# A change to a kernel

A Trainium2 kernel in raw Bass. Each change is traced through the code before it is run; then its result is given, and at the end why.

## The inputs

From the reference program:

~~~python
kernel_name = 'mk_conv_seq_d4_conv_nchw512_r2_d4b286'
~~~

The reference program's inputs, by name, type and shape:

~~~text
x: float32 [1, 256, 32, 32]
L0_conv_w_qkv: float32 [384, 256]
L0_conv_w_proj: float32 [256, 128]
L0_conv_b_proj: float32 [256]
L0_conv_pos_bias: float32 [1, 8, 16, 16]
L0_conv_gamma: float32 [256]
L0_conv_beta: float32 [256]
L1_conv_gn_gamma: float32 [256]
L1_conv_gn_beta: float32 [256]
L1_conv_wq: float32 [256, 256]
L1_conv_bq: float32 [256]
L1_conv_wk: float32 [256, 256]
L1_conv_bk: float32 [256]
L1_conv_wv: float32 [256, 256]
L1_conv_bv: float32 [256]
L1_conv_wo: float32 [256, 256]
L1_conv_bo: float32 [256]
L2_conv_gamma: float32 [256]
L2_conv_beta: float32 [256]
L2_conv_w_qkv: float32 [768, 256]
L2_conv_b_qkv: float32 [768]
L2_conv_w_proj: float32 [256, 256]
L2_conv_b_proj: float32 [256]
L3_conv_Wq: float32 [128, 256]
L3_conv_bq: float32 [128]
L3_conv_Wk: float32 [128, 256]
L3_conv_bk: float32 [128]
L3_conv_Wv: float32 [256, 256]
L3_conv_bv: float32 [256]
L3_conv_Ws: float32 [32, 256]
L3_conv_bs: float32 [32]
L3_conv_We: float32 [32, 256]
L3_conv_be: float32 [32]
~~~

## The kernel

This version passes the check below. Parts that the changes do not touch are left out, as marked.

~~~python
from contextlib import ExitStack
import concourse.bass as bass
from concourse import mybir
F32 = mybir.dt.float32
F32R = mybir.dt.float32r
ALU = mybir.AluOpType
ACT = mybir.ActivationFunctionType
AX = mybir.AxisListType
P = 128
C = 256
KC = C // P
N = 1024
HALF = 512
NH = 8
TILES = N // P
DP = 32
LEAD = (16, 12, 12)
LAG = 2
STEPS = NH * TILES
E_BUFS = 4
LAYERS = 3
HEAD_DIM = (16, 32, 32)
POS_ROWS = 4
SPLIT_ROWS = tuple(3 * d + (POS_ROWS if d == 16 else 0) for d in HEAD_DIM)
SHIFT_ROW = P - 2
RING = 3
REC_PARTS = 8
NORM_GROUP = 8
EPS_LN = 1e-5
EPS_GN = (None, 1e5, 1e-5)
L3_DIM = 32
# ... lines 32 to 34 left out
RES = 16
W_COLS = (3 * 128 + C, 4 * C, 4 * C)
def attention_chain(nc, x, w0, w1, w2, w3, pos_bias, cols, row3, out):
    ctx = ExitStack()
    with ctx:
        def sb(name, shape, dt=F32):
            return ctx.enter_context(nc.sbuf_tensor(name, shape, dt))
        def sem(name):
            return ctx.enter_context(nc.semaphore(name))
        X = sb("X", [P, KC, N])
        XN = sb("XN", [P, KC, N])
        q_full = sb("q_full", [P, 4, HALF])
# ... lines 47 to 52 left out
        V = sb("V", [P, TILES, NH * DP])
        E = sb("E", [P, E_BUFS, N])
        ones = sb("ones", [P, P])
        att = sb("att", [P, KC, N])
        pv_sb = sb("pv_sb", [P, 2, HALF])
        den_sb = sb("den_sb", [P, 2, HALF])
        rec_sb = sb("rec_sb", [P, HALF])
        W = [sb(f"W{l}", [P, KC, W_COLS[l]]) for l in range(LAYERS)]
# ... lines 61 to 70 left out
        sums_sb = sb("sums_sb", [P, HALF])
# ... lines 72 to 82 left out
        gate = sb("gate", [P, 4, TILES])
        energy = sb("energy", [P, KC, L3_DIM])
        fold = sb("fold", [P, L3_DIM])
        G_sb = sb("G_sb", [P, 3 * L3_DIM])
        esum = sb("esum", [P, 3, KC])
        pos_v = E[0:NH, 1, 0:HALF].rearrange("p (y x) -> p y x", x=RES)
        pos_t = E[0:NH, 1, HALF:N].rearrange("p (y x) -> p y x", x=RES)
        pos_in = E[0:NH, 3, 0:RES * RES].rearrange("p (y x) -> p y x", x=RES)
        pos = att[0:NH, 0, :]
        XT = E[:, :, :].rearrange("p a n -> p (a n)")[:, 0:TILES * (C + 1)].rearrange("p (t c) -> p t c", t=TILES)
        QK = V
        QK_prod = pv_sb[:, :, :].rearrange("p a (t d) -> p (a t) d", d=P)
        QS = att[:, 0, 0:TILES * L3_DIM].rearrange("p (t d) -> p t d", t=TILES)
        Ke = att[L3_DIM:2 * L3_DIM, 1, :]
        G_parts = den_sb[:, 0, 0:C + 1]
        soft = rec_sb[:, 0:KC * L3_STACK].rearrange("p (c r d) -> p c r d", c=KC, r=3)
        ke_stack = q_stack[0:L3_STACK, 0, :]
        at_stack = q_stack[0:L3_STACK, 1, 0:C]
        S = ctx.enter_context(nc.psum_tensor("S", [P, 2 * RING, HALF], F32))
        B = S[:, 0:RING, :]
        A = S[:, RING:2 * RING, :]
        PV = ctx.enter_context(nc.psum_tensor("PV", [P, HALF], F32))
        M = ctx.enter_context(nc.psum_tensor("M", [P, HALF], F32))
        B_PROJ, GAM, BET = [(0, 1), (12, 13), (24, 25)], [(2, 3), (14, 15), (26, 27)], [(4, 5), (16, 17), (28, 29)]
        BQ, BK, BV = [None, (6, 7), (18, 19)], [None, (8, 9), (20, 21)], [None, (10, 11), (22, 23)]
        BE = 30
# ... lines 109 to 118 left out
        split_ready = sem("split_ready")
        stack_dma = [sem(f"stack_dma{h}") for h in range(NH)]
        a_done, a_used = sem("a_done"), sem("a_used")
        negmax_ready, rows_done, rows_used = sem("negmax_ready"), sem("rows_done"), sem("rows_used")
        shift_dma = [sem(f"shift_dma{i}") for i in range(2)]
        b_done, e_ready, pv_done, pv_used = sem("b_done"), sem("e_ready"), sem("pv_done"), sem("pv_used")
        sums_ready, gathered = sem("sums_ready"), sem("gathered")
        rec_ready, att_ready, att_tail = sem("rec_ready"), sem("att_ready"), sem("att_tail")
        out_done, x_ready = sem("out_done"), sem("x_ready")
        stats_in, stat_ready, stat_done = sem("stats_in"), sem("stat_ready"), sem("stat_done")
        sd_ready = sem("sd_ready")
# ... lines 130 to 139 left out
        UNITS = [[("q", 0, 0), ("q", 0, 1), ("k", 0, 0), ("k", 0, 1), ("v", 0, 4), ("v", 4, 4)]]
# ... lines 141 to 144 left out
        QK0 = [sum(sum(x[0] != "v" for x in u) for u in UNITS[:l]) for l in range(LAYERS)]
        def qk_index(l, n):
            return QK0[l] + sum(x[0] != "v" for x in UNITS[l][:n])
        LATE = [{}] + 2 * [{2: 8, 4: 9, 6: 10, 8: 11}]
        STACK_DMAS = 6
        def stack_count(l):
            return 16 * STACK_DMAS * (l + 1)
        REC_LAYER = 3 * REC_PARTS + 3
        def rec_count(l, h):
            return l * REC_LAYER + (REC_PARTS * (h // 2 + 1) if h < 6 else 3 * REC_PARTS + (1 if h == 6 else 3))
        def score_unit(i):
            return i // (2 * TILES), i // 2 % TILES, i % 2
        ROWS_STEP = (2, 4, 4)
        p0 = SPLIT_ROWS[0] - POS_ROWS
        QKS_BANK, XT_BANK = (0, 2), (4, 5)
        KE_BANK = (1, 3)
        FINAL = (0, 2, 4, 5)
        UNIT_ORDER = (0, 2, 1, 3)
        QUARTER = HALF // 2
        block = ctx.enter_context(nc.Block())
        def head_source(l, h):
            return (0, 16 * h) if l == 0 else (h // 4, DP * (h % 4))
        def load_stack(eng, l, h, operands="qk"):
            c, p = head_source(l, h)
            rows = HEAD_DIM[l]
            for name in operands:
                stack, parts = (q_stack, (qH, qH, qL)) if name == "q" else (k_stack, (kH, kL, kH))
                for blk, src in enumerate(parts):
                    eng.dma_start(stack[rows * blk:rows * (blk + 1), h, :].bitcast(F32),
                                  src[p:p + rows, c, :].bitcast(F32)).then_inc(stack_dma[h], 16)
        @block.sync
        def _(sp):
            sp.dma_start(W[0][:, :, 0:2 * P], w0[:, :, 0:2 * P]).then_inc(w_in[0], 16)
            for half in range(2):
                sp.dma_start(X[:, :, HALF * half:HALF * (half + 1)],
                             x[:, :, HALF * half:HALF * (half + 1)].rearrange("c p n -> p c n")).then_inc(x_in[half], 16)
            sp.dma_start(W[0][:, :, 2 * P:], w0[:, :, 2 * P:]).then_inc(w_v, 16)
            sp.dma_start(W[1][:, :, :], w1).then_inc(w_in[1], 16)
            sp.dma_start(W[2][:, :, :], w2).then_inc(w_in[2], 16)
            sp.dma_start(W3[:, :, :], w3).then_inc(w_in[3], 16)
            sp.dma_start(bias3[:, :], row3.to_broadcast([P, L3_COLS])).then_inc(row_in, 16)
            for part, src in enumerate((posH, posL)):
                sp.wait_ge(pos_ready, part + 1)
                if part == 0:
                    sp.wait_ge(stacks_clear, 3)
                for dst, r in ((q_stack, p0 + 2 + part), (k_stack, p0 + part)):
                    sp.dma_start(dst[r:r + 1, :, :].bitcast(F32), src[:, :].bitcast(F32)).then_inc(pos_rows, 16)
            def shift_rows(l, h):
                n = l * NH + h
                sp.wait_ge(rows_used, 2 * (n + 1))
                for r, src in ((0, mH), (1, mL)):
                    row = SHIFT_ROW + r
                    sp.dma_start(q_stack[row:row + 1, h, :].bitcast(F32)
                                 .rearrange("o (t c) -> o t c", t=TILES),
                                 src[:, n % 2, :].bitcast(F32)).then_inc(shift_dma[n % 2], 16)
            for l in range(LAYERS):
                if l:
                    sp.wait_ge(b_done, 2 * STEPS * l)
                for part, name in enumerate("qk"):
                    sp.wait_ge(split_ready, QK0[l] + 2 * (part + 1))
                    load_stack(sp, l, 0, name)
                load_stack(sp, l, 1)
                for h in range(NH):
                    if h + 2 == 4 and l:
                        sp.wait_ge(split_ready, QK0[l] + 8)
                    if h + 2 < NH:
                        load_stack(sp, l, h + 2)
                    shift_rows(l, h)
            for n in range(4):
                sp.wait_ge(fin_act if n % 2 else fin_dve, n // 2 + 1)
                sp.dma_start(out[n // 2, :, HALF * (n % 2):HALF * (n % 2 + 1)],
                             XN[:, n // 2, HALF * (n % 2):HALF * (n % 2 + 1)]).then_inc(out_dma, 16)
            sp.wait_ge(out_dma, 64)
        @block.gpsimd
        def _(pool):
# ... lines 220 to 222 left out
            pool.memset(ident[:, :], 0.0).then_inc(pool_chain, 1)
            pool.memset(group_avg[:, :], 1.0 / NORM_GROUP).then_inc(pool_chain, 1)
            pool.memset(chan_avg[:, :], 1.0 / C).then_inc(const_set, 1)
            pool.memset(gather[:, :], 0.0).then_inc(pool_chain, 1)
            pool.memset(eps[:, 0:1], EPS_LN).then_inc(const_set, 1)
            pool.memset(eps[:, 1:2], EPS_GN[1]).then_inc(const_set, 1)
            pool.memset(eps[:, 2:3], EPS_GN[2]).then_inc(const_set, 1)
            pool.wait_ge(pool_chain, 3)
            pool.affine_select(out=ident[:, :], in_=ident[:, :], compare_op=ALU.not_equal, fill=1.0, base=0,
                               pattern=[[-1, P]], channel_multiplier=1).then_inc(const_set, 1)
            for par in range(2):
# ... lines 234 to 238 left out
                if par == 0:
                    pool.wait_ge(pool_chain, 5)
            pool.memset(spare[:, 0:1], 0.0).then_inc(const_set, 1)
            ga = group_avg[:, :].rearrange("p (g j) -> p g j", j=NORM_GROUP)
            pool.affine_select(out=ga, in_=ga, compare_op=ALU.is_ge, fill=0.0, base=0,
                               pattern=[[-NORM_GROUP, P // NORM_GROUP], [0, NORM_GROUP]],
                               channel_multiplier=1).then_inc(pool_chain, 1)
            pool.wait_ge(pool_chain, 8)
            pool.affine_select(out=ga, in_=ga, compare_op=ALU.is_ge, fill=0.0, base=NORM_GROUP - 1,
                               pattern=[[NORM_GROUP, P // NORM_GROUP], [0, NORM_GROUP]],
                               channel_multiplier=-1).then_inc(const_set, 1)
            pool.memset(V[:, :, :], 1.0).then_inc(v_ones, 1)
            pool.wait_ge(stacks_clear, 3)
            for dst, r in ((q_stack, p0), (k_stack, p0 + 2), (k_stack, SHIFT_ROW)):
                pool.dma_start(dst[r:r + 2, :, :].bitcast(F32), ones[:, :]).then_inc(one_rows_in, 16)
            for l in range(LAYERS):
                for unit in LATE[l].values():
                    kind, c, half = UNITS[l][unit]
                    if kind == "v":
                        continue
                    i, cols_ = qk_index(l, unit), slice(HALF * half, HALF * (half + 1))
                    pool.wait_ge(proj_used, UNIT0[l] + unit + 1)
                    pool.wait_ge(split_ready, i)
                    pool.tensor_tensor((qL if kind == "q" else kL)[:, c, cols_], q_full[:, i % 4, :],
                                       (qH if kind == "q" else kH)[:, c, cols_].bitcast(F32),
                                       ALU.subtract).then_inc(split_ready, 1)
                for h in range(NH):
                    n = l * NH + h
                    r = 64 * (h % 2)
                    last = h == NH - 1
                    if last:
                        pool.wait_ge(pv_used, 2 * (n + 1))
                        pool.wait_ge(rec_ready, rec_count(l, h) - 1)
                    else:
                        pool.wait_ge(rec_ready, rec_count(l, h))
                    if h == 0 and l:
                        pool.wait_ge(out_done, 4 * l)
                    wide = QUARTER if last else HALF
                    for half in range(2):
                        src = slice(r + DP * half, r + DP * half + DP)
                        pool.tensor_tensor(att[DP * (h % 4):DP * (h % 4) + DP, h // 4, HALF * half:HALF * half + wide],
                                           pv_sb[src, h // 2 % 2, 0:wide], rec_sb[src, 0:wide], ALU.mult).then_inc(att_ready, 1)
        @block.scalar
        def _(act):
            act.dma_start(col[:, :], cols).then_inc(cols_in, 16)
            act.wait_ge(ones_set, 1)
            act.activation(q_stack[:, NH // 2:NH, :], ones[:, 0:1].to_broadcast([P, NH // 2 * N]).rearrange("p (h n) -> p h n", n=N),
                           ACT.Copy, scale=0.0).then_inc(stacks_clear, 1)
            chain = [0]
            def link(ins):
                chain[0] += 1
                ins.then_inc(act_chain, 1)
                act.wait_ge(act_chain, chain[0])
            def project_out(l, n):
                kind, c, half = UNITS[l][n]
                u = UNIT0[l] + n
                act.wait_ge(proj_done, u + 1)
                if kind == "v":
                    t, tiles = c, half
                    if l == 0:
                        act.activation(V[:, t:t + tiles, :].rearrange("p t (h d) -> p t h d", d=DP)[:, :, :, 0:16],
                                       B[:, u % RING, :].rearrange("p (t h d) -> p t h d", t=tiles, d=16),
                                       ACT.Copy).then_inc(proj_used, 1)
                    else:
                        act.activation(V[:, t:t + tiles, :], B[:, u % RING, :].rearrange("p (t d) -> p t d", t=tiles),
                                       ACT.Copy).then_inc(proj_used, 1)
                    return
                i = qk_index(l, n)
                high = (qH if kind == "q" else kH)[:, c, HALF * half:HALF * (half + 1)]
                scale = float(HEAD_DIM[l]) ** -0.5 if kind == "q" else 1.0
                bias = 0.0
                if l:
                    bias = qbias[:, c:c + 1] if kind == "q" else col[:, BK[l][c]:BK[l][c] + 1]
                if i >= 4:
                    act.wait_ge(split_ready, i - 3)
                late = n in LATE[l].values()
                first = act.activation(q_full[:, i % 4, :], B[:, u % RING, :], ACT.Identity, bias=bias, scale=scale)
                if late:
                    first.then_inc(full_late, 1)
                    act.activation(high, B[:, u % RING, :], ACT.Identity, bias=bias, scale=scale).then_inc(proj_used, 1)
                else:
                    first.then_inc(proj_used, 1)
            def probabilities(l, i):
                h, t, half = score_unit(i)
                g, v = l * STEPS + i // 2, 2 * l * STEPS + i
                if g >= E_BUFS and half == 0:
                    act.wait_ge(pv_done, g + 1 - E_BUFS)
                act.wait_ge(b_done, v + 1)
                act.activation(E[:, g % E_BUFS, HALF * half:HALF * (half + 1)], B[:, v % RING, :],
                               ACT.Exp).then_inc(e_ready, 1)
            def sums_out(h):
                act.wait_ge(pv_done, TILES * (h + 1))
                if h:
                    act.wait_ge(gathered, h)
                act.activation(sums_sb[:, :], PV[:, :], ACT.Copy).then_inc(sums_ready, 1)
            def pv_out(l, h):
                n = l * NH + h
                r = 64 * (h % 2)
                if l:
                    act.wait_ge(pv_done, TILES * (n + 1))
                else:
                    act.wait_ge(gathered, h + 1)
                bank = PV if l else M
                if n >= 4:
                    before = (l, h - 4) if h >= 4 else (l - 1, h + NH - 4)
                    act.wait_ge(rec_ready, rec_count(*before))
                    act.wait_ge(att_ready, 2 * (n - 3))
                if l and h == 3:
                    act.wait_ge(att_tail, 2 * l)
                slot = h // 2 % 2
                if h < NH - 1:
                    act.activation(den_sb[r:r + 64, slot, :], bank[64:128, :], ACT.Copy).then_inc(pv_used, 1)
                act.activation(pv_sb[r:r + 64, slot, :], bank[0:64, :], ACT.Copy).then_inc(pv_used, 1 if h < NH - 1 else 2)
            for l in range(LAYERS):
                if l == 1:
                    for i, u in enumerate(UNIT_ORDER):
                        cs = slice(HALF * (u % 2), HALF * (u % 2 + 1))
                        act.wait_ge(ln_in, i + 1)
                        act.activation(XN[:, u // 2, cs], att[:, u // 2, cs], ACT.Square).then_inc(sq_ready, 1)
                    act.wait_ge(ln_done, 3)
                    act.activation(rstd8[:, 0, :], M[:, 8:8 + TILES], ACT.Sqrt, bias=eps[:, 0:1]).then_inc(sd_ready, 1)
# ... lines 360 to 372 left out
                        act.wait_ge(v_ones, 1)
                    project_out(l, n)
                for s in range(0, STEPS, 2):
                    if s % TILES == 0 and s:
                        if l:
                            pv_out(l, s // TILES - 1)
                        else:
                            sums_out(s // TILES - 1)
                    for i in range(2 * s, 2 * s + 4):
                        probabilities(l, i)
                    if l == 0 and s % TILES == 4 and s > TILES:
                        pv_out(l, s // TILES - 1)
                if l == 0:
                    sums_out(NH - 1)
                pv_out(l, NH - 1)
                if l < 2:
                    if l == 0:
                        act.wait_ge(const_set, 7)
                    else:
                        act.wait_ge(eps_read, 2)
                    act.activation(spare[:, 0:1], eps[:, 0:1], ACT.Sqrt).then_inc(eps_read, 1)
            act.activation(XT[:, :, C:C + 1], ones[:, 0:TILES].rearrange("p (t o) -> p t o", o=1), ACT.Copy).then_inc(xt_used, 1)
            for t in range(TILES):
                act.wait_ge(xt_done, t + 1)
                act.activation(XT[:, t, 0:C], S[:, XT_BANK[t % 2], 0:C], ACT.Copy).then_inc(xt_used, 1)
            act.wait_ge(gate_sums, TILES)
            act.activation(gate[:, 1, :], gate[:, 0, :], ACT.Exp, scale=-1.0 / 128).then_inc(gate_exp, 1)
            def key_out(half):
                cs = slice(HALF * half, HALF * (half + 1))
                act.wait_ge(ke_done, half + 1)
                act.activation(Ke[:, cs], S[L3_DIM:2 * L3_DIM, KE_BANK[half], :], ACT.Identity,
                               bias=col[L3_DIM:2 * L3_DIM, BE:BE + 1]).then_inc(ke_used, 1)
                act.activation(ke_stack[:, cs], S[0:L3_STACK, KE_BANK[half], :], ACT.Identity,
                               bias=col[0:L3_STACK, BE:BE + 1]).then_inc(ke_used, 1)
# ... lines 407 to 412 left out
            for u in (1, 3):
                act.wait_ge(vo_done, u + 1)
                act.activation(XN[:, u // 2, HALF:N], S[:, FINAL[u], :], ACT.Copy).then_inc(fin_act, 1)
        @block.vector
        def _(dve):
            chain = [0]
            def link(ins):
                chain[0] += 1
                ins.then_inc(dve_chain, 1)
                dve.wait_ge(dve_chain, chain[0])
# ... lines 423 to 445 left out
            def split(l, n):
                kind, c, half = UNITS[l][n]
                i = qk_index(l, n)
                cols_ = slice(HALF * half, HALF * (half + 1))
                dve.wait_ge(proj_used, UNIT0[l] + n + 1)
                if n not in LATE[l].values():
                    dve.tensor_copy((qH if kind == "q" else kH)[:, c, cols_], q_full[:, i % 4, :]).then_inc(high_ready, 1)
                    dve.wait_ge(high_ready, 4 * l + n + 1)
                dve.tensor_tensor((qL if kind == "q" else kL)[:, c, cols_], q_full[:, i % 4, :],
                                  (qH if kind == "q" else kH)[:, c, cols_].bitcast(F32),
                                  ALU.subtract).then_inc(split_ready, 1)
            def maxima(l, i):
                h, t, half = score_unit(i)
                n, u = l * NH + h, 2 * l * STEPS + i
                dve.wait_ge(a_done, u + 1)
                if t == 0 and half == 0 and n >= 2:
                    dve.wait_ge(negmax_ready, n - 1)
                dve.tensor_reduce(max16[:, n % 2, half * TILES + t:half * TILES + t + 1],
                                  A[:, u % RING, :], AX.X, ALU.max, negate=True).then_inc(a_used, 1)
                if t == TILES - 1 and half == 1:
                    dve.wait_ge(a_used, u + 1)
                    if n >= 2:
                        dve.wait_ge(rows_done, n - 1)
                    dve.tensor_tensor(negmax[:, n % 2, :], max16[:, n % 2, 0:TILES],
                                      max16[:, n % 2, TILES:2 * TILES], ALU.min).then_inc(negmax_ready, 1)
            def max_rows(l, h):
                n = l * NH + h
                dve.wait_ge(rows_done, n + 1)
                if n >= 2:
                    dve.wait_ge(shift_dma[n % 2], 32 * (n // 2))
                dve.tensor_copy(mH[:, n % 2, :], M[0:TILES, 0:P]).then_inc(rows_used, 1)
                dve.wait_ge(rows_used, 2 * n + 1)
                dve.tensor_tensor(mL[:, n % 2, :], M[0:TILES, 0:P], mH[:, n % 2, :].bitcast(F32),
                                  ALU.subtract).then_inc(rows_used, 1)
            def reciprocals(l, pair, part):
                n = l * NH + 2 * pair
                if part == 0:
                    dve.wait_ge(pv_used, 2 * (n + 2))
                    dve.wait_ge(att_ready, 2 * n)
                    if l and pair == 0:
                        dve.wait_ge(att_tail, 2 * l)
                cs = slice(HALF // REC_PARTS * part, HALF // REC_PARTS * (part + 1))
                dve.reciprocal(rec_sb[:, cs], den_sb[:, pair % 2, cs]).then_inc(rec_ready, 1)
            def last_heads(l):
                n = l * NH + NH - 2
                dve.wait_ge(pv_used, 2 * (n + 1))
                dve.wait_ge(att_ready, 2 * (n - 1))
                dve.reciprocal(rec_sb[0:64, :], den_sb[0:64, 1, :]).then_inc(rec_ready, 1)
                if l:
                    dve.wait_ge(pv_done, STEPS * (l + 1))
                else:
                    dve.wait_ge(gathered, NH)
                dve.wait_ge(att_ready, 2 * n)
                for part in range(2):
                    cs = slice(QUARTER * part, QUARTER * (part + 1))
                    dve.reciprocal(rec_sb[64:128, cs], (PV if l else M)[64:128, cs]).then_inc(rec_ready, 1)
                dve.wait_ge(pv_used, 2 * (n + 2))
                dve.wait_ge(rec_ready, REC_LAYER * (l + 1))
                for half in range(2):
                    src = slice(64 + DP * half, 64 + DP * half + DP)
                    dve.tensor_tensor(att[P - DP:P, KC - 1, HALF * half + QUARTER:HALF * (half + 1)],
                                      pv_sb[src, 1, QUARTER:HALF], rec_sb[src, QUARTER:HALF],
                                      ALU.mult).then_inc(att_tail, 1)
            def group_norm(l):
                g = gsmall
                dve.tensor_scalar(qbias[:, :], col[:, BQ[l][0]:BQ[l][1] + 1], float(HEAD_DIM[l]) ** -0.5, None,
                                  ALU.mult).then_inc(qbias_set, 1)
                dve.wait_ge(qbias_set, l)
                dve.wait_ge(stats_in, 4 * l)
# ... lines 515 to 519 left out
                link(dve.tensor_tensor(g[:, 2, :], g[:, 1, :], g[:, 1, :], ALU.mult))
                dve.tensor_tensor(g[:, 3, :], g[:, 2, :], mv[:, :, 1], ALU.add).then_inc(stat_ready, 1)
                dve.wait_ge(sd_ready, l + 1)
                link(dve.reciprocal(g[:, 5, :], g[:, 4, :]))
# ... lines 524 to 526 left out
                for u in UNIT_ORDER:
                    c, cs = u // 2, slice(HALF * (u % 2), HALF * (u % 2 + 1))
                    dve.tensor_scalar(XN[:, c, cs], X[:, c, cs], g[:, 5, c:c + 1], g[:, 6, c:c + 1],
                                      ALU.mult, ALU.add).then_inc(xn_ready, 1)
            def unit_stats(u):
                dve.bn_stats(stats[:, u // 2, u % 2, :],
                             X[:, u // 2, HALF * (u % 2):HALF * (u % 2 + 1)]).then_inc(stats_in, 1)
            for l in range(LAYERS):
# ... lines 535 to 546 left out
                for s in range(0, STEPS, 2):
                    if l == 0 and s % TILES == ROWS_STEP[l] and s // TILES + 1 < NH:
                        max_rows(l, s // TILES + 1)
                    for i in range(2 * (s + LEAD[l]), min(2 * (s + LEAD[l]) + 4, 2 * STEPS)):
                        maxima(l, i)
                    if l and s % TILES == ROWS_STEP[l] and s // TILES + 1 < NH:
                        max_rows(l, s // TILES + 1)
                    for s1 in (s, s + 1):
                        after = s1 - LAG - (5 if l == 0 else 1)
                        pair, part = after // (2 * TILES) - 1, after % (2 * TILES)
                        if 0 <= pair and part < REC_PARTS:
                            reciprocals(l, pair, part)
# ... lines 559 to 564 left out
                for i, u in enumerate(UNIT_ORDER):
                    c, half = u // 2, u % 2
                    cs = slice(HALF * half, HALF * (half + 1))
                    dve.wait_ge(out_done, 4 * l + i + 1)
                    dve.scalar_tensor_tensor(out=X[:, c, cs], in0=S[:, u, :], scalar=obias[:, c:c + 1],
                                             in1=X[:, c, cs], op0=ALU.add, op1=ALU.add).then_inc(x_ready, 1)
                    if l == 1 and i:
                        dve.wait_ge(x_ready, 4 * l + i)
# ... lines 573 to 576 left out
                if l == 0:
                    for i, u in enumerate(UNIT_ORDER):
                        c, half = u // 2, u % 2
                        cs = slice(HALF * half, HALF * (half + 1))
                        dve.wait_ge(ln_done, half + 1)
                        dve.tensor_tensor(att[:, c, cs], X[:, c, cs], S[:, 4 + half, :], ALU.subtract).then_inc(ln_in, 1)
                    dve.wait_ge(sd_ready, 1)
                    dve.reciprocal(rstd8[:, 1, :], rstd8[:, 0, :]).then_inc(rstd_ready, 1)
                    dve.wait_ge(ln_in, 4)
                    for i, u in enumerate(UNIT_ORDER):
# ... lines 587 to 616 left out
            def key_low(half):
                cs = slice(HALF * half, HALF * (half + 1))
                mid = slice(L3_DIM, 2 * L3_DIM)
                dve.wait_ge(ke_used, 2 * (half + 1))
                dve.tensor_tensor(ke_stack[mid, cs], Ke[:, cs], ke_stack[mid, cs].bitcast(F32),
                                  ALU.subtract).then_inc(ke_ready, 1)
# ... lines 623 to 645 left out
        def _(pe):
            def keep_warm(n):
                for _ in range(n):
                    pe.matmul(PV[:, 0:P], ones[:, :], ones[:, :], start=True, stop=True)
            def projection(l, n, chunks=range(KC)):
# ... lines 651 to 670 left out
                if KC - 1 in chunks:
                    mm.then_inc(proj_done, 1)
            def scores_for_max(l, i):
                h, t, half = score_unit(i)
                u = 2 * l * STEPS + i
                if t == 0 and half == 0:
                    pe.wait_ge(stack_dma[h], stack_count(l))
                if u >= RING:
                    pe.wait_ge(a_used, u - RING + 1)
                pe.matmul(A[:, u % RING, :], q_stack[0:SHIFT_ROW, h, P * t:P * (t + 1)],
                          k_stack[0:SHIFT_ROW, h, HALF * half:HALF * (half + 1)],
                          start=True, stop=True).then_inc(a_done, 1)
            def transpose_max(l, h):
                n = l * NH + h
                pe.wait_ge(negmax_ready, n + 1)
                if n:
                    pe.wait_ge(rows_used, 2 * n)
                if l == 0 and h >= 3:
                    pe.wait_ge(pv_used, 2 * (h - 2))
                pe.transpose(M[0:TILES, 0:P], negmax[:, n % 2, :], ident[:, :]).then_inc(rows_done, 1)
            def scores(l, i):
                h, t, half = score_unit(i)
                v = 2 * l * STEPS + i
                if t == 0 and half == 0:
                    n = l * NH + h
                    pe.wait_ge(shift_dma[n % 2], 32 * (n // 2 + 1))
                if v >= RING:
                    pe.wait_ge(e_ready, v - RING + 1)
                pe.matmul(B[:, v % RING, :], k_stack[:, h, P * t:P * (t + 1)],
                          q_stack[:, h, HALF * half:HALF * (half + 1)],
                          start=True, stop=True).then_inc(b_done, 1)
            def values(l, s):
                g, h, t = l * STEPS + s, s // TILES, s % TILES
                if t == 0 and h + l:
                    if l == 0:
                        pe.wait_ge(sums_ready, h)
                    else:
                        pe.wait_ge(pv_used, 2 * (l * NH + h))
                if l == 0:
                    pe.wait_ge(e_ready, 2 * (g + 2))
                    for r in range(4):
                        tile, half = r // 2, r % 2
                        mm = pe.matmul(PV[DP * r:DP * (r + 1), :], V[:, t + tile, DP * h:DP * (h + 1)],
                                       E[:, (g + tile) % E_BUFS, HALF * half:HALF * (half + 1)],
                                       start=(t == 0), stop=(t == TILES - 2))
                    mm.then_inc(pv_done, 2)
                    return
                for tile in range(2):
                    pe.wait_ge(e_ready, 2 * (g + tile + 1))
                    for r in range(4):
                        half = r % 2
                        mm = pe.matmul(PV[DP * r:DP * (r + 1), :],
                                       ones[:, 0:DP] if r // 2 else V[:, t + tile, DP * h:DP * (h + 1)],
                                       E[:, (g + tile) % E_BUFS, HALF * half:HALF * (half + 1)],
                                       start=(t + tile == 0), stop=(t + tile == TILES - 1))
                    mm.then_inc(pv_done, 1)
            def gather_sums(h):
                pe.wait_ge(sums_ready, h + 1)
                pe.wait_ge(rows_used, 2 * min(h + 3, NH))
                if h:
                    pe.wait_ge(pv_used, 2 * h)
                pe.matmul(M[:, :], gather[:, :], sums_sb[:, :], start=True, stop=True).then_inc(gathered, 1)
            pe.wait_ge(ones_set, 1)
            keep_warm(18)
            for l in range(LAYERS):
# ... lines 736 to 763 left out
                for a in range(0, LEAD[l], 2):
# ... lines 765 to 771 left out
                    if a + 2 == TILES:
                        transpose_max(l, 0)
                pe.wait_ge(proj_used, UNIT0[l] + len(UNITS[l]))
                for s in range(0, STEPS, 2):
                    if s >= LAG and l:
                        values(l, s - LAG)
                    if s % TILES == ROWS_STEP[l] and s // TILES + 1 < NH:
                        transpose_max(l, s // TILES + 1)
                    for i in range(2 * s, 2 * s + 4):
                        if i + 2 * LEAD[l] < 2 * STEPS:
                            scores_for_max(l, i + 2 * LEAD[l])
                        scores(l, i)
                        if l == 0 and i % 4 == 1 and s >= LAG:
                            values(l, s - LAG)
                            if s % TILES == 2 and s > TILES:
                                gather_sums(s // TILES - 1)
                values(l, STEPS - LAG)
                if l == 0:
                    gather_sums(NH - 1)
                wo = (W_COLS[l] - C)
                if l:
                    for c in range(KC):
                        for kc in range(KC):
                            mm = pe.matmul(M[:, c:c + 1], W[l][:, kc, wo + P * c:wo + P * (c + 1)],
                                           col[:, BV[l][kc]:BV[l][kc] + 1], start=(kc == 0), stop=(kc == KC - 1))
                    mm.then_inc(vb_done, 1)
                pe.wait_ge(e_ready, 2 * STEPS * (l + 1))
                pe.wait_ge(a_used, 2 * STEPS * (l + 1))
                for kc in range(KC):
                    pe.wait_ge(att_ready, 2 * (l * NH + 4 * (kc + 1)))
                    if kc == KC - 1:
                        pe.wait_ge(att_tail, 2 * (l + 1))
                    for u in UNIT_ORDER:
                        c, half = u // 2, u % 2
                        mm = pe.matmul(S[:, u, :], W[l][:, kc, wo + P * c:wo + P * (c + 1)],
                                       att[:, kc, HALF * half:HALF * (half + 1)], start=(kc == 0), stop=(kc == KC - 1))
                        if kc == KC - 1:
                            mm.then_inc(out_done, 1)
                if l == 0:
                    for half in range(2):
                        pe.wait_ge(x_ready, 2 * (half + 1))
                        for kc in range(KC):
                            mm = pe.matmul(S[:, 4 + half, :], chan_avg[:, :], X[:, kc, HALF * half:HALF * (half + 1)],
                                           start=(kc == 0), stop=(kc == KC - 1))
                        mm.then_inc(ln_done, 1)
                    for t in range(TILES):
                        if t % 4 == 0:
# ... lines 819 to 829 left out
            def keys(half, kc):
                mm = pe.matmul(S[0:L3_STACK, KE_BANK[half], :], W3[:, kc, L3_COLS:L3_COLS + L3_STACK],
                               X[:, kc, HALF * half:HALF * (half + 1)], start=(kc == 0), stop=(kc == KC - 1))
                if kc == KC - 1:
                    mm.then_inc(ke_done, 1)
            def residual(u):
                pe.matmul(S[:, FINAL[u], :], ident[:, :], X[:, u // 2, HALF * (u % 2):HALF * (u % 2 + 1)],
                          start=True, stop=False)
# ... lines 838 to 894 left out
def kernel(**inputs):
# ... lines 896 to 899 left out
    def chunks(w):
        return np.ascontiguousarray(w.reshape(KC, P, -1).transpose(1, 0, 2))
# ... lines 902 to 915 left out
    cols[0:L3_STACK, 30] = np.tile(g["L3_conv_be"], 3)
# ... lines 917 to 920 left out
    args = [nc.dram_tensor(n, a.shape, mybir.dt.from_np(a.dtype), kind="ExternalInput").ap() for n, a in arrays.items()]
    out = nc.dram_tensor("out_dram", (KC, P, N), F32, kind="ExternalOutput").ap()
# ... lines 923 to 926 left out
~~~

## The check

Each version is built for the chip and then run in the instruction-level simulator with its race detector on. The run must end, and the outputs must be finite and agree with the reference within bounds. A version can fail by a data race, a semaphore race, a deadlock, NaN or inf, wrong values, a read of memory that it has not written, or a refusal by the build. The simulator fills memory that was never written with NaN and refuses most reads of bytes that still belong to an earlier tile.

## Change 1, to the kernel above

~~~diff
--- before.py
+++ after.py
@@ -83,16 +83,19 @@
         gate = sb("gate", [P, 4, TILES])
         energy = sb("energy", [P, KC, L3_DIM])
         fold = sb("fold", [P, L3_DIM])
-        G_sb = sb("G_sb", [P, 3 * L3_DIM])
         esum = sb("esum", [P, 3, KC])
         pos_v = E[0:NH, 1, 0:HALF].rearrange("p (y x) -> p y x", x=RES)
         pos_t = E[0:NH, 1, HALF:N].rearrange("p (y x) -> p y x", x=RES)
         pos_in = E[0:NH, 3, 0:RES * RES].rearrange("p (y x) -> p y x", x=RES)
         pos = att[0:NH, 0, :]
+        odd_den = W[0][0:64, 0, 0:HALF]
+        odd_num = sums_sb[0:64, :]
+        E_sum = [XN[:, 0, :], XN[:, 1, :]] + [q_full[:, 2 * k:2 * k + 2, :].rearrange("p a n -> p (a n)") for k in range(2)]
         XT = E[:, :, :].rearrange("p a n -> p (a n)")[:, 0:TILES * (C + 1)].rearrange("p (t c) -> p t c", t=TILES)
         QK = V
         QK_prod = pv_sb[:, :, :].rearrange("p a (t d) -> p (a t) d", d=P)
         QS = att[:, 0, 0:TILES * L3_DIM].rearrange("p (t d) -> p t d", t=TILES)
+        G_sb = att[:, 0, HALF:HALF + 3 * L3_DIM]
         Ke = att[L3_DIM:2 * L3_DIM, 1, :]
         G_parts = den_sb[:, 0, 0:C + 1]
         soft = rec_sb[:, 0:KC * L3_STACK].rearrange("p (c r d) -> p c r d", c=KC, r=3)
@@ -123,6 +126,7 @@
         shift_dma = [sem(f"shift_dma{i}") for i in range(2)]
         b_done, e_ready, pv_done, pv_used = sem("b_done"), sem("e_ready"), sem("pv_done"), sem("pv_used")
         sums_ready, gathered = sem("sums_ready"), sem("gathered")
+        sum_ready, den_done, odd_ready = sem("sum_ready"), sem("den_done"), sem("odd_ready")
         rec_ready, att_ready, att_tail = sem("rec_ready"), sem("att_ready"), sem("att_tail")
         out_done, x_ready = sem("out_done"), sem("x_ready")
         stats_in, stat_ready, stat_done = sem("stats_in"), sem("stat_ready"), sem("stat_done")
@@ -154,6 +158,12 @@
             return l * REC_LAYER + (REC_PARTS * (h // 2 + 1) if h < 6 else 3 * REC_PARTS + (1 if h == 6 else 3))
         def score_unit(i):
             return i // (2 * TILES), i // 2 % TILES, i % 2
+        PAIRS = STEPS // 2
+        SUMS = PAIRS - 1
+        def sum_count(l, j):
+            return (l - 1) * SUMS + j + 1
+        def den_count(l, h, part):
+            return 2 * ((l - 1) * NH + h) + part + 1
         ROWS_STEP = (2, 4, 4)
         p0 = SPLIT_ROWS[0] - POS_ROWS
         QKS_BANK, XT_BANK = (0, 2), (4, 5)
@@ -251,6 +261,22 @@
             pool.wait_ge(stacks_clear, 3)
             for dst, r in ((q_stack, p0), (k_stack, p0 + 2), (k_stack, SHIFT_ROW)):
                 pool.dma_start(dst[r:r + 2, :, :].bitcast(F32), ones[:, :]).then_inc(one_rows_in, 16)
+            def normalise(l, h):
+                n = l * NH + h
+                r = 64 * (h % 2)
+                last = h == NH - 1
+                if last:
+                    pool.wait_ge(pv_used, 2 * (n + 1))
+                    pool.wait_ge(rec_ready, rec_count(l, h) - 1)
+                else:
+                    pool.wait_ge(rec_ready, rec_count(l, h))
+                if h == 0 and l:
+                    pool.wait_ge(out_done, 4 * l)
+                wide = QUARTER if last else HALF
+                for half in range(2):
+                    src = slice(r + DP * half, r + DP * half + DP)
+                    pool.tensor_tensor(att[DP * (h % 4):DP * (h % 4) + DP, h // 4, HALF * half:HALF * half + wide],
+                                       pv_sb[src, h // 2 % 2, 0:wide], rec_sb[src, 0:wide], ALU.mult).then_inc(att_ready, 1)
             for l in range(LAYERS):
                 for unit in LATE[l].values():
                     kind, c, half = UNITS[l][unit]
@@ -262,22 +288,27 @@
                     pool.tensor_tensor((qL if kind == "q" else kL)[:, c, cols_], q_full[:, i % 4, :],
                                        (qH if kind == "q" else kH)[:, c, cols_].bitcast(F32),
                                        ALU.subtract).then_inc(split_ready, 1)
-                for h in range(NH):
-                    n = l * NH + h
-                    r = 64 * (h % 2)
-                    last = h == NH - 1
-                    if last:
-                        pool.wait_ge(pv_used, 2 * (n + 1))
-                        pool.wait_ge(rec_ready, rec_count(l, h) - 1)
-                    else:
-                        pool.wait_ge(rec_ready, rec_count(l, h))
-                    if h == 0 and l:
-                        pool.wait_ge(out_done, 4 * l)
-                    wide = QUARTER if last else HALF
-                    for half in range(2):
-                        src = slice(r + DP * half, r + DP * half + DP)
-                        pool.tensor_tensor(att[DP * (h % 4):DP * (h % 4) + DP, h // 4, HALF * half:HALF * half + wide],
-                                           pv_sb[src, h // 2 % 2, 0:wide], rec_sb[src, 0:wide], ALU.mult).then_inc(att_ready, 1)
+                if l == 0:
+                    for h in range(NH):
+                        normalise(l, h)
+                    continue
+                pool.wait_ge(split_ready, QK0[l] + 8)
+                done = l * NH
+                for j in range(PAIRS):
+                    if j < SUMS:
+                        g, h, q = l * STEPS + 2 * j, j // 4, j % 4
+                        pool.wait_ge(e_ready, 2 * (g + 2))
+                        if done:
+                            pool.wait_ge(att_ready, 2 * done)
+                        if j >= 4:
+                            pool.wait_ge(den_done, den_count(l, h - 1, q // 2))
+                        pool.tensor_tensor(E_sum[q], E[:, g % E_BUFS, :], E[:, g % E_BUFS + 1, :], ALU.add).then_inc(sum_ready, 1)
+                    if j >= 15 and j % 8 in (7, 0):
+                        pool.wait_ge(sum_ready, sum_count(l, min(j, SUMS - 1)))
+                        normalise(l, j // 4 - 3)
+                        done += 1
+                for h in (5, 6, 7):
+                    normalise(l, h)
         @block.scalar
         def _(act):
             act.dma_start(col[:, :], cols).then_inc(cols_in, 16)
@@ -323,6 +354,8 @@
                 g, v = l * STEPS + i // 2, 2 * l * STEPS + i
                 if g >= E_BUFS and half == 0:
                     act.wait_ge(pv_done, g + 1 - E_BUFS)
+                    if l:
+                        act.wait_ge(sum_ready, sum_count(l, i // 4 - 2) if i >= 8 else (l - 1) * SUMS)
                 act.wait_ge(b_done, v + 1)
                 act.activation(E[:, g % E_BUFS, HALF * half:HALF * (half + 1)], B[:, v % RING, :],
                                ACT.Exp).then_inc(e_ready, 1)
@@ -331,24 +364,23 @@
                 if h:
                     act.wait_ge(gathered, h)
                 act.activation(sums_sb[:, :], PV[:, :], ACT.Copy).then_inc(sums_ready, 1)
-            def pv_out(l, h):
+            def pv_out(h):
+                r, slot = 64 * (h % 2), h // 2 % 2
+                act.wait_ge(gathered, h + 1)
+                if h >= 4:
+                    act.wait_ge(rec_ready, rec_count(0, h - 4))
+                    act.wait_ge(att_ready, 2 * (h - 3))
+                if h < NH - 1:
+                    act.activation(den_sb[r:r + 64, slot, :], M[64:128, :], ACT.Copy).then_inc(pv_used, 1)
+                act.activation(pv_sb[r:r + 64, slot, :], M[0:64, :], ACT.Copy).then_inc(pv_used, 1 if h < NH - 1 else 2)
+            def odd_numerators(l, h):
                 n = l * NH + h
-                r = 64 * (h % 2)
-                if l:
-                    act.wait_ge(pv_done, TILES * (n + 1))
-                else:
-                    act.wait_ge(gathered, h + 1)
-                bank = PV if l else M
-                if n >= 4:
-                    before = (l, h - 4) if h >= 4 else (l - 1, h + NH - 4)
-                    act.wait_ge(rec_ready, rec_count(*before))
-                    act.wait_ge(att_ready, 2 * (n - 3))
-                if l and h == 3:
-                    act.wait_ge(att_tail, 2 * l)
-                slot = h // 2 % 2
-                if h < NH - 1:
-                    act.activation(den_sb[r:r + 64, slot, :], bank[64:128, :], ACT.Copy).then_inc(pv_used, 1)
-                act.activation(pv_sb[r:r + 64, slot, :], bank[0:64, :], ACT.Copy).then_inc(pv_used, 1 if h < NH - 1 else 2)
+                act.wait_ge(pv_done, TILES * (n + 1))
+                act.wait_ge(pv_used, 2 * n)
+                act.activation(odd_num, PV[64:128, :], ACT.Copy).then_inc(odd_ready, 1)
+            def odd_denominators(l, h):
+                act.wait_ge(den_done, den_count(l, h, 1))
+                act.activation(odd_den[:, :], M[64:128, :], ACT.Copy).then_inc(odd_ready, 1)
             for l in range(LAYERS):
                 if l == 1:
                     for i, u in enumerate(UNIT_ORDER):
@@ -373,18 +405,23 @@
                         act.wait_ge(v_ones, 1)
                     project_out(l, n)
                 for s in range(0, STEPS, 2):
-                    if s % TILES == 0 and s:
-                        if l:
-                            pv_out(l, s // TILES - 1)
-                        else:
-                            sums_out(s // TILES - 1)
+                    h = s // TILES - 1
+                    if s % TILES == 0 and s and l == 0:
+                        sums_out(h)
                     for i in range(2 * s, 2 * s + 4):
                         probabilities(l, i)
+                        if l and s and s % TILES == 0 and i % 4 == 1:
+                            odd_numerators(l, h)
+                    if l and s > TILES and s % TILES == 2:
+                        odd_denominators(l, h)
                     if l == 0 and s % TILES == 4 and s > TILES:
-                        pv_out(l, s // TILES - 1)
+                        pv_out(h)
                 if l == 0:
                     sums_out(NH - 1)
-                pv_out(l, NH - 1)
+                    pv_out(NH - 1)
+                else:
+                    odd_numerators(l, NH - 1)
+                    odd_denominators(l, NH - 1)
                 if l < 2:
                     if l == 0:
                         act.wait_ge(const_set, 7)
@@ -477,6 +514,18 @@
                 dve.wait_ge(rows_used, 2 * n + 1)
                 dve.tensor_tensor(mL[:, n % 2, :], M[0:TILES, 0:P], mH[:, n % 2, :].bitcast(F32),
                                   ALU.subtract).then_inc(rows_used, 1)
+            def even_numerators(l, h):
+                n, r, slot = l * NH + h, 64 * (h % 2), h // 2 % 2
+                dve.wait_ge(odd_ready, den_count(l, h, 0))
+                dve.wait_ge(att_ready, 2 * (n - 3))
+                if h == 3:
+                    dve.wait_ge(att_tail, 2 * l)
+                dve.tensor_tensor(pv_sb[r:r + 64, slot, :], PV[0:64, :], odd_num, ALU.add).then_inc(pv_used, 1)
+            def even_denominators(l, h):
+                n, r, slot = l * NH + h, 64 * (h % 2), h // 2 % 2
+                dve.wait_ge(odd_ready, den_count(l, h, 1))
+                dve.wait_ge(rec_ready, rec_count(l, h - 4) if h >= 4 else rec_count(l - 1, h + NH - 4))
+                dve.tensor_tensor(den_sb[r:r + 64, slot, :], M[0:64, :], odd_den[:, :], ALU.add).then_inc(pv_used, 1)
             def reciprocals(l, pair, part):
                 n = l * NH + 2 * pair
                 if part == 0:
@@ -492,13 +541,15 @@
                 dve.wait_ge(att_ready, 2 * (n - 1))
                 dve.reciprocal(rec_sb[0:64, :], den_sb[0:64, 1, :]).then_inc(rec_ready, 1)
                 if l:
-                    dve.wait_ge(pv_done, STEPS * (l + 1))
+                    even_numerators(l, NH - 1)
+                    even_denominators(l, NH - 1)
+                    dve.wait_ge(pv_used, 2 * (n + 2))
                 else:
                     dve.wait_ge(gathered, NH)
                 dve.wait_ge(att_ready, 2 * n)
                 for part in range(2):
                     cs = slice(QUARTER * part, QUARTER * (part + 1))
-                    dve.reciprocal(rec_sb[64:128, cs], (PV if l else M)[64:128, cs]).then_inc(rec_ready, 1)
+                    dve.reciprocal(rec_sb[64:128, cs], den_sb[64:128, 1, cs] if l else M[64:128, cs]).then_inc(rec_ready, 1)
                 dve.wait_ge(pv_used, 2 * (n + 2))
                 dve.wait_ge(rec_ready, REC_LAYER * (l + 1))
                 for half in range(2):
@@ -549,10 +600,14 @@
                         max_rows(l, s // TILES + 1)
                     for i in range(2 * (s + LEAD[l]), min(2 * (s + LEAD[l]) + 4, 2 * STEPS)):
                         maxima(l, i)
+                    if l and s and s % TILES == 0:
+                        even_numerators(l, s // TILES - 1)
+                    if l and s > TILES and s % TILES == 2:
+                        even_denominators(l, s // TILES - 1)
                     if l and s % TILES == ROWS_STEP[l] and s // TILES + 1 < NH:
                         max_rows(l, s // TILES + 1)
                     for s1 in (s, s + 1):
-                        after = s1 - LAG - (5 if l == 0 else 1)
+                        after = s1 - LAG - (5 if l == 0 else 3)
                         pair, part = after // (2 * TILES) - 1, after % (2 * TILES)
                         if 0 <= pair and part < REC_PARTS:
                             reciprocals(l, pair, part)
@@ -687,6 +742,8 @@
                     pe.wait_ge(rows_used, 2 * n)
                 if l == 0 and h >= 3:
                     pe.wait_ge(pv_used, 2 * (h - 2))
+                if l and h:
+                    pe.wait_ge(pv_used, 2 * (n - 1))
                 pe.transpose(M[0:TILES, 0:P], negmax[:, n % 2, :], ident[:, :]).then_inc(rows_done, 1)
             def scores(l, i):
                 h, t, half = score_unit(i)
@@ -701,29 +758,34 @@
                           start=True, stop=True).then_inc(b_done, 1)
             def values(l, s):
                 g, h, t = l * STEPS + s, s // TILES, s % TILES
+                n = l * NH + h
                 if t == 0 and h + l:
                     if l == 0:
                         pe.wait_ge(sums_ready, h)
                     else:
-                        pe.wait_ge(pv_used, 2 * (l * NH + h))
-                if l == 0:
-                    pe.wait_ge(e_ready, 2 * (g + 2))
-                    for r in range(4):
-                        tile, half = r // 2, r % 2
-                        mm = pe.matmul(PV[DP * r:DP * (r + 1), :], V[:, t + tile, DP * h:DP * (h + 1)],
-                                       E[:, (g + tile) % E_BUFS, HALF * half:HALF * (half + 1)],
-                                       start=(t == 0), stop=(t == TILES - 2))
-                    mm.then_inc(pv_done, 2)
-                    return
-                for tile in range(2):
-                    pe.wait_ge(e_ready, 2 * (g + tile + 1))
-                    for r in range(4):
-                        half = r % 2
-                        mm = pe.matmul(PV[DP * r:DP * (r + 1), :],
-                                       ones[:, 0:DP] if r // 2 else V[:, t + tile, DP * h:DP * (h + 1)],
-                                       E[:, (g + tile) % E_BUFS, HALF * half:HALF * (half + 1)],
-                                       start=(t + tile == 0), stop=(t + tile == TILES - 1))
-                    mm.then_inc(pv_done, 1)
+                        pe.wait_ge(pv_used, 2 * n - 1)
+                pe.wait_ge(e_ready, 2 * (g + 2))
+                for r in range(4):
+                    tile, half = r // 2, r % 2
+                    mm = pe.matmul(PV[DP * r:DP * (r + 1), :], V[:, t + tile, DP * h:DP * (h + 1)],
+                                   E[:, (g + tile) % E_BUFS, HALF * half:HALF * (half + 1)],
+                                   start=(t == 0), stop=(t == TILES - 2))
+                mm.then_inc(pv_done, 2)
+            def denominators(l, h, part):
+                n = l * NH + h
+                last = h == NH - 1 and part == 1
+                if part == 0:
+                    pe.wait_ge(rows_used, 2 * min(n + 2, (l + 1) * NH))
+                    pe.wait_ge(pv_used, 2 * n)
+                pe.wait_ge(sum_ready, sum_count(l, 4 * h + 2 * part + (0 if last else 1)))
+                groups = [(E_sum[2 * part + r // 2][:, HALF * (r % 2):HALF * (r % 2 + 1)], r) for r in range(2 if last else 4)]
+                if last:
+                    g = (l + 1) * STEPS - 2
+                    groups += [(E[:, (g + r // 2) % E_BUFS, HALF * (r % 2):HALF * (r % 2 + 1)], r) for r in range(4)]
+                for k, (rhs, r) in enumerate(groups):
+                    mm = pe.matmul(M[DP * r:DP * (r + 1), :], ones[:, 0:DP], rhs, start=(part == 0),
+                                   stop=(part == 1 and k >= len(groups) - 4))
+                mm.then_inc(den_done, 1)
             def gather_sums(h):
                 pe.wait_ge(sums_ready, h + 1)
                 pe.wait_ge(rows_used, 2 * min(h + 3, NH))
@@ -773,23 +835,29 @@
                         transpose_max(l, 0)
                 pe.wait_ge(proj_used, UNIT0[l] + len(UNITS[l]))
                 for s in range(0, STEPS, 2):
-                    if s >= LAG and l:
-                        values(l, s - LAG)
                     if s % TILES == ROWS_STEP[l] and s // TILES + 1 < NH:
                         transpose_max(l, s // TILES + 1)
                     for i in range(2 * s, 2 * s + 4):
                         if i + 2 * LEAD[l] < 2 * STEPS:
                             scores_for_max(l, i + 2 * LEAD[l])
                         scores(l, i)
-                        if l == 0 and i % 4 == 1 and s >= LAG:
+                        if i % 4 == 1 and s >= LAG:
                             values(l, s - LAG)
                             if s % TILES == 2 and s > TILES:
-                                gather_sums(s // TILES - 1)
+                                if l == 0:
+                                    gather_sums(s // TILES - 1)
+                                else:
+                                    denominators(l, s // TILES - 1, 1)
+                            if s % TILES == 6 and l:
+                                denominators(l, s // TILES, 0)
                 values(l, STEPS - LAG)
                 if l == 0:
                     gather_sums(NH - 1)
+                else:
+                    denominators(l, NH - 1, 1)
                 wo = (W_COLS[l] - C)
                 if l:
+                    pe.wait_ge(pv_used, 2 * (l + 1) * NH)
                     for c in range(KC):
                         for kc in range(KC):
                             mm = pe.matmul(M[:, c:c + 1], W[l][:, kc, wo + P * c:wo + P * (c + 1)],
~~~

### Trace

**1. Inventory.**
- Buffers: `G_sb` moves to `att[:, 0, 512:608]`. `odd_den` is `W[0][0:64, 0, 0:512]`, and `odd_num` is `sums_sb[0:64]`. `E_sum` is XN chunks 0 and 1, then `q_full` slots 0-1 and 2-3.
- Semaphores: `sum_ready`, `den_done` and `odd_ready` are new. `sum_count` and `den_count` index them, with PAIRS=32 and SUMS=31.
- Pool: `normalise` becomes a function. For l>=1, pair sums are interleaved with it.
- ACT: `probabilities` gains a `sum_ready` wait. `pv_out` serves layer 0 only; `odd_numerators` and `odd_denominators` are new.
- DVE: `even_numerators` and `even_denominators` are added, `last_heads` changes, and reciprocals come two steps later.
- PE: `transpose_max` gains a `pv_used` wait, `values` is paired in all layers, `denominators` writes M, and a `pv_used` wait precedes the M matmuls.

**2. Arithmetic of the denominators.** For part 0, r=0,1 take `E_sum[0]` halves 0,1 into M rows 0:64. r=2,3 take `E_sum[1]` into rows 64:128. Part 1 adds `E_sum[2]` and `E_sum[3]`. The DVE adds `M[0:64]` and the copied `M[64:128]`, so all four pairs are summed. For the last head, part 1 has six matmuls: pair 30 from `E_sum[2]` into r=0,1, then pair 31 raw. There g=(l+1)*64-2, so slots 2 and 3 go into r=0..3. `stop` holds for k>=2, the last four. `start=(part == 0)` clears per bank and quadrant, and each r is its own quadrant, so no group clears another. The Trainium skill's PSUM page gives that granularity. The counts agree.

**3. Numerators.** `values` puts tile t in rows 0:64 and tile t+1 in rows 64:128, with start at t=0 and stop at t=6. `pv_done` rises by 2. ACT waits `g + 1 - E_BUFS`: at g=4 that is 1, met at 2; at g=5 it is 2. The head total 8*(n+1) is still reached exactly.

**4. Is M free between transposes and denominators?** Transpose h+1 is at s=8h+4, den(h,0) at 8h+6, den(h,1) at 8h+10, transpose h+2 at 8h+12. den(h,0) waits `rows_used` 2(n+2), so head h+1's rows have been read, and `pv_used` 2n. For h=7 the min gives 2(l+1)*8. Transpose h+2 waits `pv_used, 2 * (n - 1)` = 2(head h + 1), so head h is evacuated. Nothing lands inside the accumulation.

**5. Does that transpose wait deadlock?** It needs `even_denominators(h)` at DVE step 8h+10, which follows only that step's maxima. It also needs `odd_denominators(h)` after ACT's four exps of step 8h+10. The PE issues everything those need in step 8h+10, before the transpose at 8h+12. No cycle.

**6. PV handover.** ACT's `odd_numerators(h)` sits after unit i%4==1 of s=8h+8, and the PE issues `values(s-2)` at the same point, whose `e_ready` target is 2s. The DVE reads `PV[0:64]` only after `odd_ready`, so the ACT and DVE reads do not overlap. The next head's `values` waits `pv_used, 2 * n - 1`. Numerators increment before denominators per head, so 2n-1 means head n-1's numerator was read. At n=8 the value jumps 14 to 16 after ACT's last copy, and 15 is met then. In layer 1 all increments come from the DVE. ACT's `pv_used 2n` wait precedes the first `odd_ready`, so the change of incrementing engine is ordered.

**7. `odd_num` and `odd_den` reuse.** ACT waits `pv_used, 2 * n`, which covers both DVE reads for head h-1. `odd_denominators(h)` follows on ACT. `odd_den` overwrites weights of layer 0, including columns 384:512 used by its output projection. `den_done` in layer 1 comes after those PE reads in order, and matmuls complete in program order. `sums_sb` was last read by `gather_sums(7)`, and ACT waited `gathered` 8 in `pv_out`.

**8. `E_sum` storage.** XN is read by the projections. The pool waits `e_ready` of this layer, from scores issued after the PE's wait on all `proj_used`. `q_full` is protected by `split_ready, QK0[l] + 8`. Reuse inside the layer: pair 4h+q waits `den_done` of (h-1, q//2). At layer 2, XN is rewritten after `out_done`, and `q_full` after `proj_done`, both behind the last denominators. `E_sum[3]` is last written at j=27 and read by den(6,1).

**9. E slots.** The exp for pair p waits for sum p-2: at i=8 it is `sum_count(l,0)`, at i=124 pair 29. In layer 2, i<8 waits for 31, all sums of layer 1. The direct PE read of pair 31 is covered by ACT's final `den_done` wait. That wait also orders the XT writes into E after layer 2, since den(7,1) waited for sum 30.

**10. Can the pool stall the chain?** `normalise(0)` follows sum 15 and needs rec 8 parts. With after=s1-5, pair 0 runs at s1=21..28, pair 1 at 37..44, pair 2 at 53..60. Act needs sum 16 only at s=36. Pair 1 part 0 needs heads 0,1 normalised, after sum 16 (tiles 32,33), before s=36. Pair 2 at s1=53 needs heads 2,3, after sums 23 and 24 (tile 49). Head 4 follows j=31 with rec 24 from s1=60. Heads 5, 6, 7 follow. All resolve forward in time.

**11. DVE evacuation waits.** `even_numerators(4)` at s=40 needs head 0 normalised; h=6 at s=56 needs head 2; h=7 needs head 3. All are earlier. `att_tail` guards h=3. `even_denominators` for h=4 needs rec 8 (s=28); for h=6,7 rec 16 (s=44). Head pairs are complete at s=18, 34 and 50, before reciprocals at 21, 37 and 53.

**12. Tail.** `last_heads` waits for head 6 and heads through 4, then performs head 7's two adds and self-waits `pv_used 2(n+2)` before reading `den_sb[64:128,1]`. The removed `pv_done` wait is subsumed by `odd_ready`. The PE then waits `pv_used` 2(l+1)*8 before writing M columns. If the unseen DVE lines waited on `vb_done` before calling `last_heads`, this would cycle. Those lines are left out, and no printed line shows such an order.

**13. Operand legality.** Each new DVE add has one PSUM input and one SBUF input starting at partition 0, and fp32 output at 0 or 64 in SBUF. The pool adds touch only SBUF. The new `E_sum` views are plain 1024-column fp32 rows.

**14. `G_sb`.** QS ends at column 256, `G_sb` spans 512:608 of chunk 0, and Ke is in chunk 1. Its users are left out. No allocation grows.

**15. Weighing.** No printed line yields a race, stall or wrong sum. The riskiest new access is the denominator accumulation in M beside the transposes, closed by `pe.wait_ge(pv_used, 2 * (n - 1))` and the `rows_used` wait. What remains is the hidden order around `last_heads` and the `G_sb` users. The forecast is a pass.

Verdict before the run: it passes the check (chance of passing: 85 in 100).

### Result

The version passed the check.

## Why change 1 passed

A near version failed with a data race:

~~~text
RaceCondition: Serialization hazard (Pool instruction with Q7 core 2 reading SBUF partitions 32-47 then Pool instruction with Q7 core 0 reading SBUF partitions 32-47): the earlier instruction is Pool instruction #63 and engine Pool is only synchronized with Pool instructions through #61 when the current instruction issues; two Q7 cores both reading, or both writing, the same 16 SBUF partitions at the same time can corrupt data and hang the Pool engine (seen on trn2 hardware). Make the Pool engine wait for the earlier instruction's completion before it issues the current one.
Earlier instruction:
[cut]
~~~

From that version to this one:

~~~diff
--- before.py
+++ after.py
@@ -293,15 +293,19 @@
                         normalise(l, h)
                     continue
+                pool.wait_ge(split_ready, QK0[l] + 8)
+                done = l * NH
                 for j in range(PAIRS):
                     if j < SUMS:
                         g, h, q = l * STEPS + 2 * j, j // 4, j % 4
                         pool.wait_ge(e_ready, 2 * (g + 2))
+                        if done:
+                            pool.wait_ge(att_ready, 2 * done)
                         if j >= 4:
                             pool.wait_ge(den_done, den_count(l, h - 1, q // 2))
                         pool.tensor_tensor(E_sum[q], E[:, g % E_BUFS, :], E[:, g % E_BUFS + 1, :], ALU.add).then_inc(sum_ready, 1)
-                    if j >= 15 and j % 8 == 7:
+                    if j >= 15 and j % 8 in (7, 0):
+                        pool.wait_ge(sum_ready, sum_count(l, min(j, SUMS - 1)))
                         normalise(l, j // 4 - 3)
-                    if j >= 15 and j % 8 == 0:
-                        normalise(l, j // 4 - 3)
+                        done += 1
                 for h in (5, 6, 7):
                     normalise(l, h)
@@ -779,6 +783,7 @@
                     g = (l + 1) * STEPS - 2
                     groups += [(E[:, (g + r // 2) % E_BUFS, HALF * (r % 2):HALF * (r % 2 + 1)], r) for r in range(4)]
-                for rhs, r in groups:
-                    mm = pe.matmul(M[DP * r:DP * (r + 1), :], ones[:, 0:DP], rhs, start=(part == 0), stop=(part == 1))
+                for k, (rhs, r) in enumerate(groups):
+                    mm = pe.matmul(M[DP * r:DP * (r + 1), :], ones[:, 0:DP], rhs, start=(part == 0),
+                                   stop=(part == 1 and k >= len(groups) - 4))
                 mm.then_inc(den_done, 1)
             def gather_sums(h):
~~~

The riskiest place is the Pool queue in layers 1 and 2. Full-height adds into `E_sum[q]` start at partition 0, while `normalise` for an even head reads `src` at start 32 in its second half. By the message, cores are counted from the start partition. So core 2 of an add and core 0 of that product both read partitions 32-47.

The near version ran `normalise(l, j // 4 - 3)` straight after the add. The reported pair, core 2 then core 0, fits that order. It likely is `E_sum` for j=15 then `normalise(l, 0)`, though the message names neither. Its synchronization reached only #61, not #63.

This version places `pool.wait_ge(sum_ready, sum_count(l, min(j, SUMS - 1)))` before `normalise`. At j=31 it resolves to sum 30, the last add. For the reverse order, `if done: pool.wait_ge(att_ready, 2 * done)` holds the next add, with `done = l * NH` covering the previous layer's heads. A version with only one of the two waits was not run. The diff also adds the `split_ready` wait and narrows `stop`; neither stands between an add and the `normalise` after it, so neither removes the reported pair.

The rule comes from the message. The GPSIMD page adds that consecutive Pool instructions are no barrier between Q7 cores.

On a chip. No chip run of this version is shown, and a pass in the simulator leaves that open.

The trace in hindsight. The forecast was right. Steps 4 to 11 closed the M, PV, `E_sum` and E reuse with the right waits: `2 * (n - 1)` for the transpose, 15 at n=8, sum 29 at i=124. Step 10 treated the Pool order only as a stall question. For the Pool, step 13 checked only that "The pool adds touch only SBUF", and step 15 named the M accumulation as the riskiest access, so no step examined two Pool cores on the same partitions, the fault of the near version. Step 12's doubt about `vb_done` before `last_heads` and step 14's unseen users of `G_sb` rested on left-out lines. The pass settles both for the simulator.

To carry over. When a change interleaves Pool instructions whose operands start at different partitions, map the cores from each start and require a completion wait in both directions wherever different cores meet the same 16 partitions.
